# A change to a kernel

A Trainium2 kernel in Tile for eight cores. Each change is traced through the code before it is run; then its result is given, and at the end why.

## The inputs

From the reference program:

~~~python
kernel_name = 'mk_hybrid_d1_jaxref_r8_dc054c'
~~~

The reference program's inputs, by name, type and shape, before any split over the cores:

~~~text
L0_attn_a_x: bfloat16 [1, 2048, 128]
L0_attn_a_Wq: bfloat16 [128, 128]
L0_attn_a_Wk: bfloat16 [128, 128]
L0_attn_a_Wv: bfloat16 [128, 128]
L0_attn_a_Wo: bfloat16 [128, 128]
L0_attn_b_qkv_w: bfloat16 [128, 384]
L0_attn_b_qkv_b: bfloat16 [384]
L0_attn_b_out_w: bfloat16 [128, 128]
L0_attn_b_out_b: bfloat16 [128]
L0_ffn_ln1_g: bfloat16 [128]
L0_ffn_ln1_b: bfloat16 [128]
L0_ffn_Wqkv: bfloat16 [128, 384]
L0_ffn_bqkv: bfloat16 [384]
L0_ffn_Wo: bfloat16 [128, 128]
L0_ffn_bo: bfloat16 [128]
L0_ffn_ln2_g: bfloat16 [128]
L0_ffn_ln2_b: bfloat16 [128]
L0_ffn_gate_w: bfloat16 [128, 8]
L0_ffn_W1: bfloat16 [8, 128, 512]
L0_ffn_b1: bfloat16 [8, 512]
L0_ffn_W2: bfloat16 [8, 512, 128]
L0_ffn_b2: bfloat16 [8, 128]
L0_ffn_rW1: bfloat16 [128, 512]
L0_ffn_rb1: bfloat16 [512]
L0_ffn_rW2: bfloat16 [512, 128]
L0_ffn_rb2: bfloat16 [128]
L0_ffn_coef_w: bfloat16 [128, 2]
L0_ffn_coef_b: bfloat16 [2]
~~~

## The kernel

This version passes the check below. Parts that the changes do not touch are left out, as marked.

~~~python
import numpy as np
import concourse.bass as bass
import concourse.tile as tile
from concourse import mybir
from concourse.kernels.custom_comms.mesh import tile_mesh_allgather_device, tile_mesh_alltoall_device
F32 = mybir.dt.float32
F32R = mybir.dt.float32r
BF = mybir.dt.bfloat16
F16 = mybir.dt.float16
AF = mybir.ActivationFunctionType
ALU = mybir.AluOpType
AX = mybir.AxisListType
G8 = [list(range(8))]
SHIFT = 40.0
SCALE = float(1.0 / np.sqrt(8.0))
BIG = 3.0e38
VOFF = (0, 17, 51, 102)
def input_shard_spec():
    return {}
def _const_table():
    c = np.zeros((128, 512), np.float32)
    p = np.arange(128)
    c[:, 0:128] = np.eye(128)
    c[:, 128] = np.where(p // 32 == 2, -1.0, 0.0)
    c[:, 129] = np.where(p // 32 == 1, -1.0, 0.0)
    c[:, 224:228] = (p[:, None] < 96) & (p[:, None] % 32 // 8 == np.arange(4)[None, :])
    c[:, 130:146] = p[:, None] - 8.0 * np.arange(16)[None, :]
    c[:, 146:162] = (p[:, None] // 8 == np.arange(16)[None, :]).astype(np.float32)
    c[:, 162:178] = -0.5
# ... lines 30 to 39 left out
def _rank_table():
    t = np.zeros((8, 128, 16), np.float32)
    for r in range(8):
        t[r, :, 0] = r
        t[r, :, 1:9] = (np.arange(8) < r).astype(np.float32)[None, :]
    return t
def kernel(tc, ins, outs):
    nc = tc.nc
    I = {k.replace("L0_", ""): v for k, v in ins.items()}
# ... lines 49 to 52 left out
    V = nc.vector
    P = nc.gpsimd
    A = nc.scalar
    T = nc.tensor
    import contextlib
    es = contextlib.ExitStack()
    with es:
        cst = es.enter_context(tc.tile_pool(name="cst", bufs=1))
        wk = es.enter_context(tc.tile_pool(name="wk", bufs=2))
        pp = es.enter_context(tc.tile_pool(name="pp", bufs=3))
        psS = es.enter_context(tc.tile_pool(name="psS", bufs=2, space=bass.MemoryType.PSUM))
        psT = es.enter_context(tc.tile_pool(name="psT", bufs=2, space=bass.MemoryType.PSUM))
        psO = es.enter_context(tc.tile_pool(name="psO", bufs=2, space=bass.MemoryType.PSUM))
        def S():
            return psS.tile([128, 1024], F32, name="S", tag="S")
        def S5():
            return psT.tile([128, 512], F32, name="T", tag="T")
        xx = cst.tile([128, 4, 128], BF, name="xx")
# ... lines 71 to 75 left out
        ct = cst.tile([128, 512], F32, name="ct")
        nc.scalar.dma_start(out=ct[:], in_=ctab[:, :])
        rt = cst.tile([128, 16], F32, name="rt")
        nc.sync.dma_start(out=rt[:], in_=rtab[bass.ds(pid, 1), :, :].rearrange("e p f -> (e p) f"))
        wla = cst.tile([128, 4, 128], BF, name="wla")
        for n, k in enumerate(("Wq", "Wk", "Wv", "Wo")):
            nc.scalar.dma_start(out=wla[:, n, :], in_=I["attn_a_" + k][:, :])
        wqkv = cst.tile([128, 384], BF, name="wqkv")
        nc.sync.dma_start(out=wqkv[:], in_=I["ffn_Wqkv"][:, :])
        wof = cst.tile([128, 128], BF, name="wof")
        nc.sync.dma_start(out=wof[:], in_=I["ffn_Wo"][:, :])
        qkvw = cst.tile([128, 384], BF, name="qkvw")
        nc.sync.dma_start(out=qkvw[:], in_=I["attn_b_qkv_w"][:, :])
        outw = cst.tile([128, 128], BF, name="outw")
        nc.sync.dma_start(out=outw[:], in_=I["attn_b_out_w"][:, :])
        gw = cst.tile([128, 10], BF, name="gw")
        nc.sync.dma_start(out=gw[:, 0:8], in_=I["ffn_gate_w"][:, :])
        nc.sync.dma_start(out=gw[:, 8:10], in_=I["ffn_coef_w"][:, :])
        colb = cst.tile([128, 8], BF, name="colb")
# ... lines 95 to 97 left out
        brow = cst.tile([128, 1424], BF, name="brow")
# ... lines 99 to 110 left out
        w1 = cst.tile([128, 9, 512], BF, name="w1")
        w2 = cst.tile([128, 9, 4, 128], BF, name="w2")
        def load_experts(after):
            ld = []
            for e in range(0, 8, 2):
                ld.append(nc.sync.dma_start(out=w1[:, e : e + 2, :], in_=I["ffn_W1"][e : e + 2].rearrange("e d f -> d e f")))
                ld.append(nc.sync.dma_start(
                    out=w2[:, e : e + 2], in_=I["ffn_W2"][e : e + 2].rearrange("e (c p) d -> p e c d", p=128)))
            ld.append(nc.sync.dma_start(out=w1[:, 8, :], in_=I["ffn_rW1"][:, :]))
            ld.append(nc.sync.dma_start(out=w2[:, 8], in_=I["ffn_rW2"].rearrange("(c p) d -> p c d", p=128)))
            for d in ld:
                tc.add_manual_dep(d.ins, after.ins.name,
                                  mybir.DependencyInfo(mybir.DependencyClass.Sync, mybir.DependencyReason.DATA),
                                  reason="expert weights behind the first exchange")
        ident = ct[:, 0:128]
        sq, sk = ct[:, 128:129], ct[:, 129:130]
# ... lines 127 to 130 left out
        identb = cst.tile([128, 128], BF, name="identb")
        V.tensor_copy(identb[:], ident)
        zeros = cst.tile([128, 512], F16, name="zeros")
        V.memset(zeros[:], 0.0)
        ones = cst.tile([128, 128], F16, name="ones")
        V.memset(ones[:], 1.0)
        negc = cst.tile([128, 1], F32, name="negc")
        V.memset(negc[:], -SHIFT)
        cmask = cst.tile([128, 16], F32, name="cmask")
        V.tensor_scalar(cmask[:], ct[:, 130:146], rt[:, 0:1], BIG, op0=ALU.is_le, op1=ALU.mult)
        lmask = ct[:, 256:384]
        ohe = cst.tile([128, 9, 128], F16, name="ohe")
        colf = cst.tile([128, 8], F32, name="colf")
        g1c, b1c, g2c, b2c = (colf[:, n : n + 1] for n in range(4))
        bvx = cst.tile([128, 128], BF, name="bvx")
        hmb = cst.tile([128, 16], BF, name="hmb")
        pmb = cst.tile([128, 8], BF, name="pmb")
        wpad = {}
        for nm in ("ka", "qa", "kf", "qf", "bq"):
            t = cst.tile([128, 4, 128], BF, name="wp_" + nm)
            if nm in ("ka", "qa"):
                P.memset(t[:], 0.0)
            wpad[nm] = t
        def dup(dst, src, parts=128):
            V.tensor_copy(
                dst[:parts, :, 0:96].rearrange("p g (t x) -> p g t x", t=3),
                src.rearrange("p (g x) -> p g x", x=32).unsqueeze(2).to_broadcast([parts, 4, 3, 32]),
            )
# ... lines 159 to 163 left out
        wvo = cst.tile([128, 256], BF, name="wvo")
        V.tensor_copy(wvo[:], sw[:, 256:512])
        wva, woa = wvo[:, 0:128], wvo[:, 128:256]
        wvf = wqkv[:, 256:384]
        def late_consts():
            for nm in ("kf", "qf", "bq"):
                P.memset(wpad[nm][:], 0.0)
            dup(wpad["kf"], wqkv[:, 128:256])
            dup(wpad["qf"], wqkv[:, 0:128])
            dup(wpad["bq"], brow[0:1, BQ : BQ + 128], 1)
            V.tensor_copy(colf[:, 0:5], colb[:, 0:5])
            V.tensor_copy(bvx[:], colb[:, 4:5].to_broadcast([128, 128]))
            V.tensor_copy(ohe[:], ident[:, 0:9].unsqueeze(2).to_broadcast([128, 9, 128]))
            V.tensor_copy(hmb[:], hmask)
            V.tensor_copy(pmb[:], rt[:, 1:9])
        sets = []
        for n in range(3):
            k = cst.tile([128, 8, 4, 128], F16, name=f"K{n}")
            t = cst.tile([128, 8, 4, 170], F32R, name=f"V{n}")
            sets.append((k, t))
        def clear(n):
            t = sets[n][1][:].rearrange("p r g x -> p (r g) x")
            last = 0
            for i in range(4):
                f = VOFF[i] + 17 * i
                if f > last:
                    A.copy(t[:, :, last:f], zeros[:, 0:1].unsqueeze(2).to_broadcast([128, 32, f - last]))
                A.copy(t[:, :, f + 16 : f + 17], ones[:, 0:32].unsqueeze(2))
                last = f + 17
        def stats(x, n=1):
            mv = wk.tile([128, n, 2], F32, name="mv", tag=f"mv{n}")
            st = wk.tile([128, n, 6], F32, name="st", tag=f"st{n}")
            for k in range(n):
                V.bn_stats(st[:, k, :], x[:, k, :])
                V.bn_aggr(mv[:, k, :], st[:, k, :])
            return mv
        def rpow(mv, n, mul, add):
            v = wk.tile([128, n], F32, name="ve", tag=f"ve{n}")
            r = wk.tile([128, n], F32, name="rr", tag=f"rr{n}")
            P.tensor_scalar(v[:], mv[:, :, 1], mul, add, op0=ALU.mult, op1=ALU.add)
            P.tensor_tensor(r[:], v[:], nhalf[:, 0:n], op=ALU.pow)
            return r
        def norm(dst, x, mv, r, k=0):
            V.tensor_scalar(dst, x, mv[:, k, 0:1], r[:, k : k + 1], op0=ALU.subtract, op1=ALU.mult)
        def split(src, hi, lo, act=False):
            if act:
                A.copy(hi, src)
            else:
                V.tensor_copy(hi, src)
            V.tensor_tensor(lo, src, hi, op=ALU.subtract)
        def expand(dst, src, s, act=False):
            hi = wk.tile([128, 512], F16, name="hi", tag="exp")
            if act:
                A.copy(hi[:], src)
            else:
                V.tensor_copy(hi[:], src)
            V.scalar_tensor_tensor(dst, hi[:], s, src, op0=ALU.mult, op1=ALU.add)
        Qs = []
        for n in range(2):
            q = cst.tile([128, 4, 4, 128], F16, name=f"Q{n}")
            Qs.append(q)
        def qproj(Q, xh, xl, w, bias):
            s = S5()
            for g in range(4):
                o = s[:, 128 * g : 128 * g + 128]
                lw = w[:, g, :]
                T.matmul(o, lhsT=lw, rhs=xh, start=True, stop=False)
                T.matmul(o, lhsT=lw, rhs=xl, start=False, stop=bias is None)
                if bias is not None:
                    T.matmul(o, lhsT=bias[:, g, :], rhs=ones[:], start=False, stop=True)
            t = wk.tile([128, 4, 128], F16, name="qt", tag="qt", bufs=1)
            expand(t[:].rearrange("p g t -> p (g t)"), s[:], sq)
            for i in range(4):
                V.tensor_scalar(Q[:, :, i, :], t[:], ct[:, 224 + i : 225 + i], None, op0=ALU.mult)
        def kv_share(st, sh, wkp, wv, tag):
            K, Vt = st
            s = S5()
            for g in range(4):
                o = s[:, 128 * g : 128 * g + 128]
                T.matmul(o, lhsT=wkp[:, g, :], rhs=sh[:, 0, :], start=True, stop=False)
                T.matmul(o, lhsT=wkp[:, g, :], rhs=sh[:, 1, :], start=False, stop=True)
            kp = wk.tile([128, 512], F16, name="kp", tag="kp")
            expand(kp[:], s[:], sk)
            tile_mesh_allgather_device(
                tc, K[:].rearrange("p r g t -> p r (g t)"), kp[:], "R p f -> S p R f", replica_groups=G8)
            yield
            s = S5()
            o = s[:, 0:128]
            T.matmul(o, lhsT=sh[:, 0, :], rhs=wv, start=True, stop=False)
            T.matmul(o, lhsT=sh[:, 1, :], rhs=wv, start=False, stop=True)
            vp = wk.tile([128, 16, 2, 8], F16, name="vp", tag="vp")
            split(o.rearrange("p (h d) -> p h d", d=8), vp[:, :, 0, :], vp[:, :, 1, :])
            vg = wk.tile([128, 8, 256], F16, name="vg", tag="vg")
            tile_mesh_allgather_device(
                tc, vg[:], vp[:].rearrange("p h t d -> p (h t d)"), "R p f -> S p R f", replica_groups=G8)
            yield
            return vg
        def v_spread(st, vg):
            ins = None
            for i in range(4):
                f = VOFF[i] + 17 * i
                ins = V.tensor_copy(st[1][:, :, :, f : f + 16].rearrange("p r g x -> p (r g) x"),
                              vg[:].rearrange("p r (g i x) -> p (r g) i x", g=4, i=4)[:, :, i, :])
            yield
            return ins
        def newO():
            o = psO.tile([128, 512], F32, name="O", tag="O")
            T.matmul(o[:68, :], lhsT=zeros[:, 0:68], rhs=zeros[:], start=True, stop=False, skip_group_check=True)
            return o
        def pv(O, Vt, kb, g, i, rhs, c0, c1, last):
            T.matmul(
                O[: 17 * (i + 1), 128 * g + c0 : 128 * g + c1],
                lhsT=Vt[:, kb, g, VOFF[i] : VOFF[i] + 17 * (i + 1)],
                rhs=rhs,
                start=False,
                stop=last,
                skip_group_check=True,
            )
        class Flow:
            def __init__(self):
                self.fg, self.bg, self.prev = [], [], []
            def push(self, steps):
                self.fg.extend(steps)
            def start(self, gen, name="c", hi=False):
                ch = {"name": name, "hi": hi, "n": 0, "gen": gen, "wait": 0, "done": False, "val": None}
                self.bg.append(ch)
                return ch
            def adv(self, ch):
                if ch["wait"] > 0:
                    ch["wait"] -= 1
                    return
                ch["n"] += 1
                with nc.named_scope(f'{ch["name"]}_{ch["n"]}'), tc.high_priority() if ch["hi"] else contextlib.nullcontext():
                    try:
                        r = next(ch["gen"])
                    except StopIteration as e:
                        ch["done"], ch["val"] = True, e.value
                if ch["done"]:
                    self.bg.remove(ch)
                    return
                if isinstance(r, list):
                    self.fg[0:0] = r
                    ch["wait"] = len(r)
            def tick(self):
                if self.fg:
                    qk, rest = self.fg.pop(0)
                    s = qk()
                    self.prev.append(lambda: rest(s))
                    if len(self.prev) > 2:
                        self.prev.pop(0)()
                else:
                    while self.prev:
                        self.prev.pop(0)()
                    for ch in self.bg:
                        ch["wait"] = 0
                for ch in list(self.bg):
                    self.adv(ch)
            def drain(self, ch):
                while not ch["done"]:
                    self.tick()
                return ch["val"]
            def go(self, left=0):
                while len(self.fg) > left:
                    self.tick()
            def flush(self):
                self.go()
                while self.prev:
                    self.prev.pop(0)()
        fl = Flow()
        def seg(Q, st, O, last):
            K, Vt = st
            def mk(g, kp):
                def qk():
                    s = S()
                    for k in range(2):
                        T.matmul(s[:, 512 * k : 512 * k + 512], lhsT=K[:, 2 * kp + k, g, :], rhs=Q[:, g, :, :],
                                 start=True, stop=True)
                    pt = pp.tile([128, 1024], F32R, name="P", tag="P")
                    A.activation(pt[:], s[:], AF.Exp, bias=negc[:], scale=SCALE)
                    return pt
                def rest(pt):
                    for i in range(4):
                        for k in range(2):
                            c = 512 * k + 128 * i
                            pv(O, Vt, 2 * kp + k, g, i, pt[:, c : c + 128],
                               0, 128, last and g == 3 and kp == 3 and i == 3 and k == 1)
                return qk, rest
            return [mk(g, kp) for kp in range(4) for g in range(4)]
        def causal_steps(Q, O, st, kbs, base, fin):
            ws = [min(128, 128 - 16 * (kb - base)) for kb in kbs]
            units = []
            for kb, w in zip(kbs, ws):
                units += [(kb, w, g) for g in range(4)]
            steps, bank, used = [], [], 512
            for u in units:
                if used + 4 * u[1] > 512 or (bank and bank[-1][0] != u[0]):
                    bank, used = [], 0
                    if not steps or len(steps[-1]) == 2:
                        steps.append([])
                    steps[-1].append(bank)
                bank.append(u + (used,))
                used += 4 * u[1]
            def mk(banks, end):
                wide = [b[-1][3] + 4 * b[-1][1] for b in banks]
                def qk():
                    s = S()
                    for n, b in enumerate(banks):
                        for kb, w, g, c in b:
                            T.matmul(s[:, 512 * n + c : 512 * n + c + 4 * w], lhsT=st[0][:, kb % 8, g, :],
                                     rhs=Q[:, g, :, 128 - w : 128], start=True, stop=True)
                    pt = pp.tile([128, 1024], F32R, name="P", tag="P")
                    if len(banks) == 2 and wide[0] == wide[1]:
                        v = lambda t: t[:].rearrange("p (b c) -> p b c", b=2)[:, :, 0 : wide[0]]
                    else:
                        v = lambda t: t[:, 0 : 512 * (len(banks) - 1) + wide[-1]]
                    A.activation(v(pt), v(s), AF.Exp, bias=negc[:], scale=SCALE)
                    for n, b in enumerate(banks):
                        kb, w = b[0][0], b[0][1]
                        if kb >= base:
                            dg = pt[:, 512 * n : 512 * n + wide[n]].rearrange("p (a c) -> p a c", c=w)[:, :, 0:16]
                            V.tensor_tensor(dg, dg.bitcast(F32),
                                            cmask[:].unsqueeze(1).to_broadcast([128, wide[n] // w, 16]), op=ALU.min)
                    return pt
                def rest(pt):
                    for n, b in enumerate(banks):
                        for kb, w, g, c in b:
                            for i in range(4):
                                o = 512 * n + c + i * w
                                pv(O, st[1], kb % 8, g, i, pt[:, o : o + w], 128 - w, 128,
                                   end and n == len(banks) - 1 and g == 3 and i == 3)
                return qk, rest
            return [mk(b, fin and n == len(steps) - 1) for n, b in enumerate(steps)]
        def context(O):
            osb = wk.tile([68, 512], F32, name="osb", tag="osb", bufs=1)
            V.tensor_copy(osb[:], O[:68, :])
            yield 1
            s = S5()
            for g in range(4):
                T.matmul(s[:, 64 * g : 64 * g + 36], lhsT=osb[:, 128 * g : 128 * g + 128], rhs=sel, start=True, stop=True)
            t = s[:, 0:256].rearrange("p (g c) -> p g c", g=4)[:, :, 0:36].rearrange("p g (i c) -> p g i c", c=9)
            rs = wk.tile([128, 4, 4], F32, name="rs", tag="rs")
            V.reciprocal(rs[:], t[:, :, :, 8])
            c = wk.tile([128, 128], F32, name="ctx", tag="ctx")
            V.tensor_tensor(
                c[:].rearrange("p (g i d) -> p g i d", g=4, i=4), t[:, :, :, 0:8],
                rs[:].unsqueeze(3).to_broadcast([128, 4, 4, 8]), op=ALU.mult)
            yield 1
            s2 = S5()
            T.transpose(s2[:, 0:128], c[:], ident)
            ch = wk.tile([128, 2, 128], F16, name="ch", tag="ch")
            split(s2[:, 0:128], ch[:, 0, :], ch[:, 1, :])
            yield 1
            return ch
        def doubly(x, tag):
            mv = stats(x[:].unsqueeze(1))
            r = rpow(mv, 1, 1.0 + 1e-5, 1e-10)
            z = wk.tile([128, 128], F32, name="z", tag="z")
            norm(z[:], x[:], mv, r)
            yield 2
            s = S5()
            T.transpose(s[:, 0:128], z[:], ident)
            xg = wk.tile([128, 128], F32, name="xg", tag="xg")
            V.tensor_scalar(xg[:], s[:, 0:128], g1c, b1c, op0=ALU.mult, op1=ALU.add)
            sh = wk.tile([128, 2, 128], F16, name="sh", tag="sh")
            split(xg[:], sh[:, 0, :], sh[:, 1, :])
            return sh
        def unorm(x):
            mv = stats(x[:].unsqueeze(1))
            r = rpow(mv, 1, 1.0, 1e-5)
            u = wk.tile([128, 128], F32, name="u", tag="u", bufs=4)
            norm(u[:], x[:], mv, r)
            return u
        def ffn_tail(O, xres):
# ... lines 437 to 444 left out
            h = wk.tile([128, 128], F32, name="h", tag="h")
            V.tensor_tensor(h[:], o, u[:], op=ALU.add)
            acc = wk.tile([128, 128], F32, name="acc", tag="acc")
# ... lines 448 to 450 left out
            t = wk.tile([128, 128], F32, name="t", tag="t")
# ... lines 452 to 455 left out
            xt = wk.tile([128, 128], F32, name="xt", tag="xt")
            V.tensor_scalar(xt[:], s[:, 0:128], g2c, b2c, op0=ALU.mult, op1=ALU.add)
            xs = wk.tile([128, 2, 128], F16, name="xs", tag="xs")
# ... lines 459 to 465 left out
            lg = wk.tile([128, 10], F32, name="lg", tag="lg")
            V.tensor_copy(lg[:], o)
            mx = wk.tile([128, 2], F32, name="mx", tag="mx")
            V.tensor_reduce(mx[:, 0:1], lg[:, 0:8], axis=AX.X, op=ALU.max)
            V.tensor_reduce(mx[:, 1:2], lg[:, 8:10], axis=AX.X, op=ALU.max)
            d = wk.tile([128, 10], F32, name="d", tag="d")
            V.tensor_scalar(d[:, 0:8], lg[:, 0:8], mx[:, 0:1], None, op0=ALU.subtract)
            V.tensor_scalar(d[:, 8:10], lg[:, 8:10], mx[:, 1:2], None, op0=ALU.subtract)
            ex = wk.tile([128, 10], F32, name="ex", tag="ex")
            P.tensor_tensor(ex[:], econ, d[:], op=ALU.pow)
            sm = wk.tile([128, 2], F32, name="sm", tag="sm")
            V.tensor_reduce(sm[:, 0:1], ex[:, 0:8], axis=AX.X, op=ALU.add)
            V.tensor_reduce(sm[:, 1:2], ex[:, 8:10], axis=AX.X, op=ALU.add)
            ri = wk.tile([128, 2], F32, name="ri", tag="ri")
            V.reciprocal(ri[:], sm[:])
            gc = wk.tile([128, 2], F32, name="gc", tag="gc")
            V.tensor_scalar(gc[:], ex[:, 8:10], ri[:, 1:2], None, op0=ALU.mult)
            V.tensor_tensor(gc[:, 0:1], gc[:, 0:1], ri[:, 0:1], op=ALU.mult)
            w = wk.tile([128, 8], F32, name="w", tag="w")
            V.tensor_scalar(w[:], lg[:, 0:8], mx[:, 0:1], gc[:, 0:1], op0=ALU.is_equal, op1=ALU.mult)
            he = wk.tile([128, 36, 128], F16, name="he", tag="he", bufs=1)
            hf = he[:].rearrange("p u t -> p (u t)")
            w1f = w1[:].rearrange("p e f -> p (e f)")
            def mk(u0, n):
                def qk():
                    s = S()
                    for j in range(n):
                        k = (u0 + j) * 128
                        o = s[:, 128 * j : 128 * j + 128]
                        T.matmul(o, lhsT=w1f[:, k : k + 128], rhs=xs[:, 0, :], start=True, stop=False)
                        e, f = divmod(k, 512)
                        T.matmul(o, lhsT=brow[:, B1 + f : B1 + f + 128], rhs=ohe[:, e, :], start=False, stop=True)
                    A.activation(hf[:, u0 * 128 : (u0 + n) * 128], s[:, 0 : 128 * n], AF.Gelu)
                def rest(s):
                    pass
                return qk, rest
            yield [mk(u0, min(8, 36 - u0)) for u0 in range(0, 36, 8)]
            yield 1
            for e0, n in ((0, 4), (4, 4), (8, 1)):
                s = S5()
# ... lines 506 to 517 left out
        def first_parts(n):
            z = wk.tile([128, 128], F32, name="z", tag="z")
            mv, r = mvr[n // 2]
            norm(z[:], xx[:, n, :], mv, r, n % 2)
            s = S5()
            T.transpose(s[:, 0:128], z[:], ident)
            qs = wk.tile([128, 2, 128], F16, name="qs", tag="qs")
            split(s[:, 0:128], qs[:, 0, :], qs[:, 1, :])
            return qs
        def attn1_tail(O, h, st):
# ... lines 528 to 532 left out
            x1 = wk.tile([128, 128], F32, name="x1", tag="x1")
            V.tensor_tensor(x1[:], o, xo[:, h, :], op=ALU.add)
            sh = yield from doubly(x1, f"f1{h}")
            sx = cst.tile([128, 8, 32], F32, name=f"sx{h}")
# ... lines 537 to 542 left out
            rx = cst.tile([128, 8, 32], F32, name=f"rx{h}")
# ... lines 544 to 547 left out
        def own_x1(rx, h):
            rx2 = wk.tile([128, 16, 8], F32, name="rx2", tag="rx2")
            V.tensor_copy(rx2[:], rx[:, :, 0:16].rearrange("p r j -> p j r"))
            yield 1
            s = S5()
            T.transpose(s[:, 0:128], rx2[:].rearrange("p j r -> p (j r)"), ident)
            x1o = cst.tile([128, 128], F32, name=f"x1o{h}")
            V.tensor_copy(x1o[:], s[:, 0:128])
            yield
            return x1o
        def own_q(rx, h):
            qs = wk.tile([128, 2, 128], F16, name="qs", tag="qs")
            for t in range(2):
                V.tensor_copy(
                    qs[:, t, :].rearrange("p (j r) -> p j r", r=8),
                    rx[:, :, 16 + 8 * t : 24 + 8 * t].bitcast(F16).rearrange("p r j -> p j r"))
            yield 1
            q = Qs[h]
            qproj(q, qs[:, 0, :], qs[:, 1, :], wpad["qf"], wpad["bq"])
            yield
            return q
        def linear_local(x, h):
            mv = stats(x[:].unsqueeze(1))
            r = rpow(mv, 1, 1.0, 1e-5)
            z = wk.tile([128, 128], F32, name="z", tag="z")
            norm(z[:], x[:], mv, r)
            yield 2
            s = S5()
            T.transpose(s[:, 0:128], z[:], ident)
            xh = wk.tile([128, 128], F16, name="xlh", tag="xlh")
            V.tensor_copy(xh[:], s[:, 0:128])
            yield 1
            s = S5()
            for n in range(2):
                o = s[:, 128 * n : 128 * n + 128]
                T.matmul(o, lhsT=qkvw[:, 128 * n : 128 * n + 128], rhs=xh[:], start=True, stop=False)
                T.matmul(o, lhsT=brow[:, BLIN + 128 * n : BLIN + 128 * n + 128], rhs=ones[:], start=False, stop=True)
            t = S5()
            o = t[:, 0:256]
            T.matmul(o, lhsT=xh[:], rhs=qkvw[:, 128:384], start=True, stop=False)
            T.matmul(o, lhsT=ones[:], rhs=brow[:, BLIN + 128 : BLIN + 384], start=False, stop=True)
            mn = wk.tile([128, 384], F32, name="mn", tag="mn", bufs=1)
            V.tensor_scalar(mn[:, 0:256], s[:, 0:256], 0.0, None, op0=ALU.min)
            V.tensor_scalar(mn[:, 256:384], t[:, 0:128], 0.0, None, op0=ALU.min)
            em = wk.tile([128, 384], F32, name="em", tag="em", bufs=1)
            A.activation(em[:], mn[:], AF.Exp)
            qk = wk.tile([128, 384], BF, name="qkl", tag="qkl")
            V.scalar_tensor_tensor(qk[:, 256:384], t[:, 0:128], 0.0, em[:, 256:384], op0=ALU.max, op1=ALU.add)
            va = wk.tile([128, 16, 9], BF, name="va", tag="va")
            V.memset(va[:, :, 8:9], 1.0)
            V.tensor_copy(va[:, :, 0:8], t[:, 128:256].rearrange("p (h d) -> p h d", d=8))
            V.scalar_tensor_tensor(qk[:, 0:256], s[:, 0:256], 0.0, em[:, 0:256], op0=ALU.max, op1=ALU.add)
            yield 2
            s2 = S5()
            T.matmul(s2[:, 0:144], lhsT=qk[:, 256:384], rhs=va[:].rearrange("p h d -> p (h d)"), start=True, stop=True)
            cb = cst.tile([128, 16, 9], BF, name=f"cb{h}")
            V.tensor_tensor(cb[:], s2[:, 0:144].rearrange("p (h d) -> p h d", d=9),
                            hmask.unsqueeze(2).to_broadcast([128, 16, 9]), op=ALU.mult)
            gc = cst.tile([128, 8, 144], BF, name=f"gC{h}")
            tile_mesh_allgather_device(tc, gc[:], cb[:].rearrange("p h d -> p (h d)"), "R p f -> S p R f", replica_groups=G8)
            qxat = wk.tile([128, 2, 16, 128], BF, name="qxat", tag="he", bufs=1)
            qx, at = qxat[:, 0], qxat[:, 1]
            V.tensor_tensor(qx, qk[:, 0:128].unsqueeze(1).to_broadcast([128, 16, 128]),
                            hmb[:].unsqueeze(2).to_broadcast([128, 16, 128]), op=ALU.mult)
            yield 1
            for b in range(4):
                s = S5()
                T.matmul(s[:], lhsT=qk[:, 128:256], rhs=qx[:, 4 * b : 4 * b + 4, :], start=True, stop=True)
                V.tensor_tensor(at[:, 4 * b : 4 * b + 4, :], s[:].rearrange("p (h t) -> p h t", h=4),
                                lmask.unsqueeze(1).to_broadcast([128, 4, 128]), op=ALU.mult)
                yield
            return qk, va, at, gc
        def linear_tail(x, loc, prior, h):
            qk, va, at, gc = loc
            gm = wk.tile([128, 8, 144], BF, name="gm", tag="gm", bufs=1)
# ... lines 623 to 631 left out
            dn = wk.tile([128, 16], F32, name="dn", tag="dn")
            V.tensor_scalar(dn[:], sv[:, :, 8], 1e-6, None, op0=ALU.add)
            V.reciprocal(dn[:], dn[:])
            c = wk.tile([128, 128], F32, name="ctx", tag="ctx")
# ... lines 636 to 640 left out
            ch = wk.tile([128, 2, 128], F16, name="ch", tag="ch")
# ... lines 642 to 648 left out
            x3 = cst.tile([128, 128], F32, name=f"x3{h}")
# ... lines 650 to 653 left out
            qproj(q, sh[:, 0, :], sh[:, 1, :], wpad["qf"], wpad["bq"])
# ... lines 655 to 657 left out
        KV1, KV2 = (2, 0), (1, 2)
        ov = out.rearrange("o (h r p) d -> h p (o r) d", h=2, p=128)
        def f1_in(O, h):
            rx = yield from attn1_tail(O, h, sets[KV1[h]])
            q = yield from own_q(rx, h)
            x1o = yield from own_x1(rx, h)
            return q, x1o
        def mid(O, x1o, h, box):
            x2 = yield from ffn_tail(O, x1o)
            loc = yield from linear_local(x2, h)
            box[h] = loc[3]
            x3, q = yield from linear_tail(x2, loc, box[0] if h else None, h)
            return q, x3
        def last(O, x3, h):
            y = yield from ffn_tail(O, x3)
            yb = cst.tile([128, 128], BF, name=f"yb{h}")
            V.tensor_copy(yb[:], y[:])
            yg = wk.tile([128, 8, 128], BF, name="yg", tag="vg")
            tile_mesh_allgather_device(tc, yg[:], yb[:], "R p f -> S p R f", replica_groups=G8)
            nc.sync.dma_start(out=ov[h], in_=yg[:])
# ... lines 678 to 682 left out
        vga = []
        for h in range(2):
            vga.append(fl.drain(fl.start(kv_share(sets[h], first_parts(h), wpad["ka"], wva, f"a{h}"), f"k{h}")))
            qs = first_parts(2 + h)
            qproj(Qs[h], qs[:, 0, :], qs[:, 1, :], wpad["qa"], None)
        v0 = fl.drain(fl.start(v_spread(sets[0], vga[0]), "v0"))
        load_experts(v0)
        Oa = [newO(), newO()]
        for grp in ([0], [1], [2], [3], [4], [5], [6, 7]):
            fl.push(causal_steps(Qs[0], Oa[0], sets[0], grp, 0, grp == [6, 7]))
        fl.tick()
        clear(1)
        clear(2)
        p = fl.start(v_spread(sets[1], vga[1]), "v1")
        fl.go(4)
        late_consts()
        fl.go()
        for kb in range(8):
            fl.push(causal_steps(Qs[1], Oa[1], sets[0], [kb], 8, False))
        fl.tick()
        fl.tick()
        a = fl.start(f1_in(Oa[0], 0), "f1A")
        for grp in ([8], [9], [10], [11], [12], [13], [14, 15]):
            fl.push(causal_steps(Qs[1], Oa[1], sets[1], grp, 8, grp == [14, 15]))
        fl.go()
        fl.flush()
        b = fl.start(f1_in(Oa[1], 1), "f1B")
        q0, x10 = fl.drain(a)
        O0 = newO()
        fl.push(seg(q0, sets[KV1[0]], O0, False))
        q1, x11 = fl.drain(b)
        fl.push(seg(q0, sets[KV1[1]], O0, True))
        fl.go()
        O1 = newO()
        fl.push(seg(q1, sets[KV1[0]], O1, False) + seg(q1, sets[KV1[1]], O1, True))
        box = {}
        fl.tick()
        fl.tick()
        a = fl.start(mid(O0, x10, 0, box), "mA")
        fl.go()
        fl.flush()
        b = fl.start(mid(O1, x11, 1, box), "mB")
        q0, x30 = fl.drain(a)
        O0 = newO()
        fl.push(seg(q0, sets[KV2[0]], O0, False))
        q1, x31 = fl.drain(b)
        fl.push(seg(q0, sets[KV2[1]], O0, True))
        fl.go()
        O1 = newO()
        fl.push(seg(q1, sets[KV2[0]], O1, False) + seg(q1, sets[KV2[1]], O1, True))
        fl.tick()
        fl.tick()
        a = fl.start(last(O0, x30, 0), "lA")
        fl.go()
        fl.flush()
        b = fl.start(last(O1, x31, 1), "lB")
# ... lines 739 to 741 left out
~~~

## The check

Each version is built for the chip and then run in the instruction-level simulator with its race detector on. The run must end, and the outputs must be finite and agree with the reference within bounds. A version can fail by a data race, a semaphore race, a deadlock, NaN or inf, wrong values, a read of memory that it has not written, or a refusal by the build. The simulator fills memory that was never written with NaN and refuses most reads of bytes that still belong to an earlier tile. Tile gives a tile its slot at its first write; tiles of one tag take their slots in the order in which the code first writes them, while other ready work may be reordered; a deadlock over slots is found when the kernel is built.

## Change 1, to the kernel above

~~~diff
--- before.py
+++ after.py
@@ -11,7 +11,7 @@
 ALU = mybir.AluOpType
 AX = mybir.AxisListType
 G8 = [list(range(8))]
-SHIFT = 40.0
+SHIFT = 113.0
 SCALE = float(1.0 / np.sqrt(8.0))
 BIG = 3.0e38
 VOFF = (0, 17, 51, 102)
@@ -21,9 +21,9 @@
     c = np.zeros((128, 512), np.float32)
     p = np.arange(128)
     c[:, 0:128] = np.eye(128)
-    c[:, 128] = np.where(p // 32 == 2, -1.0, 0.0)
-    c[:, 129] = np.where(p // 32 == 1, -1.0, 0.0)
-    c[:, 224:228] = (p[:, None] < 96) & (p[:, None] % 32 // 8 == np.arange(4)[None, :])
+    m = p % 32
+    c[:, 128] = np.where((m >= 16) & (m < 24), -1.0, 0.0)
+    c[:, 129] = np.where((m >= 8) & (m < 16), -1.0, 0.0)
     c[:, 130:146] = p[:, None] - 8.0 * np.arange(16)[None, :]
     c[:, 146:162] = (p[:, None] // 8 == np.arange(16)[None, :]).astype(np.float32)
     c[:, 162:178] = -0.5
@@ -59,10 +59,10 @@
     with es:
         cst = es.enter_context(tc.tile_pool(name="cst", bufs=1))
         wk = es.enter_context(tc.tile_pool(name="wk", bufs=2))
-        pp = es.enter_context(tc.tile_pool(name="pp", bufs=3))
-        psS = es.enter_context(tc.tile_pool(name="psS", bufs=2, space=bass.MemoryType.PSUM))
-        psT = es.enter_context(tc.tile_pool(name="psT", bufs=2, space=bass.MemoryType.PSUM))
-        psO = es.enter_context(tc.tile_pool(name="psO", bufs=2, space=bass.MemoryType.PSUM))
+        pp = es.enter_context(tc.tile_pool(name="pp", bufs=4))
+        psS = es.enter_context(tc.tile_pool(name="psS", bufs=3, space=bass.MemoryType.PSUM))
+        psT = es.enter_context(tc.tile_pool(name="psT", bufs=1, space=bass.MemoryType.PSUM))
+        psO = es.enter_context(tc.tile_pool(name="psO", bufs=1, space=bass.MemoryType.PSUM))
         def S():
             return psS.tile([128, 1024], F32, name="S", tag="S")
         def S5():
@@ -134,8 +134,6 @@
         V.memset(zeros[:], 0.0)
         ones = cst.tile([128, 128], F16, name="ones")
         V.memset(ones[:], 1.0)
-        negc = cst.tile([128, 1], F32, name="negc")
-        V.memset(negc[:], -SHIFT)
         cmask = cst.tile([128, 16], F32, name="cmask")
         V.tensor_scalar(cmask[:], ct[:, 130:146], rt[:, 0:1], BIG, op0=ALU.is_le, op1=ALU.mult)
         lmask = ct[:, 256:384]
@@ -146,15 +144,17 @@
         hmb = cst.tile([128, 16], BF, name="hmb")
         pmb = cst.tile([128, 8], BF, name="pmb")
         wpad = {}
-        for nm in ("ka", "qa", "kf", "qf", "bq"):
-            t = cst.tile([128, 4, 128], BF, name="wp_" + nm)
-            if nm in ("ka", "qa"):
+        for nm in ("ka", "qa", "kf", "qf", "bq", "bqa", "bk"):
+            t = cst.tile([128, 16, 32], BF, name="wp_" + nm)
+            if nm in ("ka", "qa", "bqa", "bk"):
                 P.memset(t[:], 0.0)
             wpad[nm] = t
+        V.memset(wpad["bk"][0:1, :, 24:25], 1.0)
+        V.memset(wpad["bqa"][0:1, :, 24:25], -SHIFT)
         def dup(dst, src, parts=128):
             V.tensor_copy(
-                dst[:parts, :, 0:96].rearrange("p g (t x) -> p g t x", t=3),
-                src.rearrange("p (g x) -> p g x", x=32).unsqueeze(2).to_broadcast([parts, 4, 3, 32]),
+                dst[:parts, :, 0:24].rearrange("p h (t d) -> p h t d", t=3),
+                src.rearrange("p (h d) -> p h d", d=8).unsqueeze(2).to_broadcast([parts, 16, 3, 8]),
             )
         sw = S5()
         for n in range(4):
@@ -171,6 +171,7 @@
             dup(wpad["kf"], wqkv[:, 128:256])
             dup(wpad["qf"], wqkv[:, 0:128])
             dup(wpad["bq"], brow[0:1, BQ : BQ + 128], 1)
+            V.memset(wpad["bq"][0:1, :, 24:25], -SHIFT)
             V.tensor_copy(colf[:, 0:5], colb[:, 0:5])
             V.tensor_copy(bvx[:], colb[:, 4:5].to_broadcast([128, 128]))
             V.tensor_copy(ohe[:], ident[:, 0:9].unsqueeze(2).to_broadcast([128, 9, 128]))
@@ -218,30 +219,21 @@
             else:
                 V.tensor_copy(hi[:], src)
             V.scalar_tensor_tensor(dst, hi[:], s, src, op0=ALU.mult, op1=ALU.add)
-        Qs = []
-        for n in range(2):
-            q = cst.tile([128, 4, 4, 128], F16, name=f"Q{n}")
-            Qs.append(q)
-        def qproj(Q, xh, xl, w, bias):
+        Qs = [cst.tile([128, 4, 128], F16, name=f"Q{n}") for n in range(2)]
+        def padded(sh, w, bias):
             s = S5()
             for g in range(4):
                 o = s[:, 128 * g : 128 * g + 128]
-                lw = w[:, g, :]
-                T.matmul(o, lhsT=lw, rhs=xh, start=True, stop=False)
-                T.matmul(o, lhsT=lw, rhs=xl, start=False, stop=bias is None)
-                if bias is not None:
-                    T.matmul(o, lhsT=bias[:, g, :], rhs=ones[:], start=False, stop=True)
-            t = wk.tile([128, 4, 128], F16, name="qt", tag="qt", bufs=1)
-            expand(t[:].rearrange("p g t -> p (g t)"), s[:], sq)
-            for i in range(4):
-                V.tensor_scalar(Q[:, :, i, :], t[:], ct[:, 224 + i : 225 + i], None, op0=ALU.mult)
+                T.matmul(o, lhsT=w[:, 4 * g : 4 * g + 4, :], rhs=sh[:, 0, :], start=True, stop=False)
+                T.matmul(o, lhsT=w[:, 4 * g : 4 * g + 4, :], rhs=sh[:, 1, :], start=False, stop=False)
+                T.matmul(o, lhsT=bias[:, 4 * g : 4 * g + 4, :], rhs=ones[:], start=False, stop=True)
+            return s
+        def qproj(Q, sh, w, bias):
+            s = padded(sh, w, bias)
+            expand(Q[:].rearrange("p g t -> p (g t)"), s[:], sq)
         def kv_share(st, sh, wkp, wv, tag):
             K, Vt = st
-            s = S5()
-            for g in range(4):
-                o = s[:, 128 * g : 128 * g + 128]
-                T.matmul(o, lhsT=wkp[:, g, :], rhs=sh[:, 0, :], start=True, stop=False)
-                T.matmul(o, lhsT=wkp[:, g, :], rhs=sh[:, 1, :], start=False, stop=True)
+            s = padded(sh, wkp, wpad["bk"])
             kp = wk.tile([128, 512], F16, name="kp", tag="kp")
             expand(kp[:], s[:], sk)
             tile_mesh_allgather_device(
@@ -266,19 +258,25 @@
                               vg[:].rearrange("p r (g i x) -> p (r g) i x", g=4, i=4)[:, :, i, :])
             yield
             return ins
-        def newO():
-            o = psO.tile([128, 512], F32, name="O", tag="O")
-            T.matmul(o[:68, :], lhsT=zeros[:, 0:68], rhs=zeros[:], start=True, stop=False, skip_group_check=True)
-            return o
-        def pv(O, Vt, kb, g, i, rhs, c0, c1, last):
-            T.matmul(
-                O[: 17 * (i + 1), 128 * g + c0 : 128 * g + c1],
-                lhsT=Vt[:, kb, g, VOFF[i] : VOFF[i] + 17 * (i + 1)],
-                rhs=rhs,
-                start=False,
-                stop=last,
-                skip_group_check=True,
-            )
+        class Out:
+            def __init__(self):
+                self.t = None
+            def pv(self, Vt, kb, g, i, rhs, c0, c1):
+                if self.t is None:
+                    self.t = psO.tile([128, 512], F32, name="O", tag="O")
+                    T.matmul(self.t[:68, :], lhsT=zeros[:, 0:68], rhs=zeros[:], start=True, stop=False, skip_group_check=True)
+                T.matmul(
+                    self.t[: 17 * (i + 1), 128 * g + c0 : 128 * g + c1],
+                    lhsT=Vt[:, kb, g, VOFF[i] : VOFF[i] + 17 * (i + 1)],
+                    rhs=rhs,
+                    start=False,
+                    stop=False,
+                    skip_group_check=True,
+                )
+            def end(self):
+                T.matmul(self.t[:68, :], lhsT=zeros[:, 0:68], rhs=zeros[:], start=False, stop=True, skip_group_check=True)
+                self.sb = wk.tile([68, 512], F32, name="osb", tag="osb")
+                V.tensor_copy(self.sb[:], self.t[:68, :])
         class Flow:
             def __init__(self):
                 self.fg, self.bg, self.prev = [], [], []
@@ -309,15 +307,16 @@
                     qk, rest = self.fg.pop(0)
                     s = qk()
                     self.prev.append(lambda: rest(s))
-                    if len(self.prev) > 2:
+                    if len(self.prev) > 1:
                         self.prev.pop(0)()
                 else:
                     while self.prev:
                         self.prev.pop(0)()
                     for ch in self.bg:
                         ch["wait"] = 0
-                for ch in list(self.bg):
-                    self.adv(ch)
+                for n in range(2):
+                    for ch in list(self.bg):
+                        self.adv(ch)
             def drain(self, ch):
                 while not ch["done"]:
                     self.tick()
@@ -330,73 +329,52 @@
                 while self.prev:
                     self.prev.pop(0)()
         fl = Flow()
+        def step(Q, st, O, units, last, masked=()):
+            K, Vt = st
+            wide = [128 - c for _, c in units]
+            wt = 4 * sum(wide)
+            def qk():
+                ss = [S(), S()]
+                o = 0
+                for (kb, c), w in zip(units, wide):
+                    for g in range(4):
+                        for i in range(4):
+                            T.matmul(ss[i // 2][:, 512 * (i % 2) + o : 512 * (i % 2) + o + w],
+                                     lhsT=K[32 * i : 32 * i + 32, kb, g, :], rhs=Q[32 * i : 32 * i + 32, g, c:],
+                                     start=True, stop=True, skip_group_check=True)
+                        o += w
+                pts = []
+                for s in ss:
+                    pt = pp.tile([128, 1024], F32R, name="P", tag="P")
+                    v = lambda t: t[:].rearrange("p (b c) -> p b c", b=2)[:, :, 0:wt]
+                    A.activation(v(pt), v(s), AF.Exp, scale=SCALE)
+                    o = 0
+                    for (kb, c), w in zip(units, wide):
+                        if kb in masked:
+                            dg = v(pt)[:, :, o : o + 4 * w].rearrange("p b (g c) -> p b g c", c=w)[:, :, :, 0:16]
+                            V.tensor_tensor(dg, dg.bitcast(F32),
+                                            cmask[:].unsqueeze(1).unsqueeze(1).to_broadcast([128, 2, 4, 16]), op=ALU.min)
+                        o += 4 * w
+                    pts.append(pt)
+                return pts
+            def rest(pts):
+                for n, pt in enumerate(pts):
+                    for b in range(2):
+                        o = 512 * b
+                        for (kb, c), w in zip(units, wide):
+                            for g in range(4):
+                                O.pv(Vt, kb, g, 2 * n + b, pt[:, o : o + w], c, 128)
+                                o += w
+                if last:
+                    O.end()
+            return qk, rest
         def seg(Q, st, O, last):
-            K, Vt = st
-            def mk(g, kp):
-                def qk():
-                    s = S()
-                    for k in range(2):
-                        T.matmul(s[:, 512 * k : 512 * k + 512], lhsT=K[:, 2 * kp + k, g, :], rhs=Q[:, g, :, :],
-                                 start=True, stop=True)
-                    pt = pp.tile([128, 1024], F32R, name="P", tag="P")
-                    A.activation(pt[:], s[:], AF.Exp, bias=negc[:], scale=SCALE)
-                    return pt
-                def rest(pt):
-                    for i in range(4):
-                        for k in range(2):
-                            c = 512 * k + 128 * i
-                            pv(O, Vt, 2 * kp + k, g, i, pt[:, c : c + 128],
-                               0, 128, last and g == 3 and kp == 3 and i == 3 and k == 1)
-                return qk, rest
-            return [mk(g, kp) for kp in range(4) for g in range(4)]
-        def causal_steps(Q, O, st, kbs, base, fin):
-            ws = [min(128, 128 - 16 * (kb - base)) for kb in kbs]
-            units = []
-            for kb, w in zip(kbs, ws):
-                units += [(kb, w, g) for g in range(4)]
-            steps, bank, used = [], [], 512
-            for u in units:
-                if used + 4 * u[1] > 512 or (bank and bank[-1][0] != u[0]):
-                    bank, used = [], 0
-                    if not steps or len(steps[-1]) == 2:
-                        steps.append([])
-                    steps[-1].append(bank)
-                bank.append(u + (used,))
-                used += 4 * u[1]
-            def mk(banks, end):
-                wide = [b[-1][3] + 4 * b[-1][1] for b in banks]
-                def qk():
-                    s = S()
-                    for n, b in enumerate(banks):
-                        for kb, w, g, c in b:
-                            T.matmul(s[:, 512 * n + c : 512 * n + c + 4 * w], lhsT=st[0][:, kb % 8, g, :],
-                                     rhs=Q[:, g, :, 128 - w : 128], start=True, stop=True)
-                    pt = pp.tile([128, 1024], F32R, name="P", tag="P")
-                    if len(banks) == 2 and wide[0] == wide[1]:
-                        v = lambda t: t[:].rearrange("p (b c) -> p b c", b=2)[:, :, 0 : wide[0]]
-                    else:
-                        v = lambda t: t[:, 0 : 512 * (len(banks) - 1) + wide[-1]]
-                    A.activation(v(pt), v(s), AF.Exp, bias=negc[:], scale=SCALE)
-                    for n, b in enumerate(banks):
-                        kb, w = b[0][0], b[0][1]
-                        if kb >= base:
-                            dg = pt[:, 512 * n : 512 * n + wide[n]].rearrange("p (a c) -> p a c", c=w)[:, :, 0:16]
-                            V.tensor_tensor(dg, dg.bitcast(F32),
-                                            cmask[:].unsqueeze(1).to_broadcast([128, wide[n] // w, 16]), op=ALU.min)
-                    return pt
-                def rest(pt):
-                    for n, b in enumerate(banks):
-                        for kb, w, g, c in b:
-                            for i in range(4):
-                                o = 512 * n + c + i * w
-                                pv(O, st[1], kb % 8, g, i, pt[:, o : o + w], 128 - w, 128,
-                                   end and n == len(banks) - 1 and g == 3 and i == 3)
-                return qk, rest
-            return [mk(b, fin and n == len(steps) - 1) for n, b in enumerate(steps)]
+            return [step(Q, st, O, [(kb, 0)], last and kb == 7) for kb in range(8)]
+        def causal(Q, st, O):
+            return [step(Q, st, O, [(kb, 16 * kb) for kb in kbs], kbs[-1] == 7, kbs)
+                    for kbs in ((0,), (1,), (2,), (3,), (4, 5), (6, 7))]
         def context(O):
-            osb = wk.tile([68, 512], F32, name="osb", tag="osb", bufs=1)
-            V.tensor_copy(osb[:], O[:68, :])
-            yield 1
+            osb = O.sb
             s = S5()
             for g in range(4):
                 T.matmul(s[:, 64 * g : 64 * g + 36], lhsT=osb[:, 128 * g : 128 * g + 128], rhs=sel, start=True, stop=True)
@@ -501,8 +479,8 @@
                 return qk, rest
             yield [mk(u0, min(8, 36 - u0)) for u0 in range(0, 36, 8)]
             yield 1
-            for e0, n in ((0, 4), (4, 4), (8, 1)):
-                s = S5()
+            for e0, n in ((0, 8), (8, 1)):
+                s = S() if n > 1 else S5()
                 for j in range(n):
                     e = e0 + j
                     o = s[:, 128 * j : 128 * j + 128]
@@ -563,7 +541,7 @@
                     rx[:, :, 16 + 8 * t : 24 + 8 * t].bitcast(F16).rearrange("p r j -> p j r"))
             yield 1
             q = Qs[h]
-            qproj(q, qs[:, 0, :], qs[:, 1, :], wpad["qf"], wpad["bq"])
+            qproj(q, qs, wpad["qf"], wpad["bq"])
             yield
             return q
         def linear_local(x, h):
@@ -577,13 +555,13 @@
             xh = wk.tile([128, 128], F16, name="xlh", tag="xlh")
             V.tensor_copy(xh[:], s[:, 0:128])
             yield 1
-            s = S5()
+            s = S()
             for n in range(2):
                 o = s[:, 128 * n : 128 * n + 128]
                 T.matmul(o, lhsT=qkvw[:, 128 * n : 128 * n + 128], rhs=xh[:], start=True, stop=False)
                 T.matmul(o, lhsT=brow[:, BLIN + 128 * n : BLIN + 128 * n + 128], rhs=ones[:], start=False, stop=True)
-            t = S5()
-            o = t[:, 0:256]
+            t = s[:, 512:768]
+            o = t
             T.matmul(o, lhsT=xh[:], rhs=qkvw[:, 128:384], start=True, stop=False)
             T.matmul(o, lhsT=ones[:], rhs=brow[:, BLIN + 128 : BLIN + 384], start=False, stop=True)
             mn = wk.tile([128, 384], F32, name="mn", tag="mn", bufs=1)
@@ -651,7 +629,7 @@
             sh = yield from doubly(x3, f"f2{h}")
             vg = yield from kv_share(sets[KV2[h]], sh, wpad["kf"], wvf, f"f2{h}")
             q = Qs[h]
-            qproj(q, sh[:, 0, :], sh[:, 1, :], wpad["qf"], wpad["bq"])
+            qproj(q, sh, wpad["qf"], wpad["bq"])
             yield
             yield from v_spread(sets[KV2[h]], vg)
             return x3, q
@@ -680,61 +658,55 @@
             mv = stats(xx[:, 2 * h : 2 * h + 2], 2)
             mvr.append((mv, rpow(mv, 2, 1.0, 1e-5)))
         clear(0)
-        vga = []
-        for h in range(2):
-            vga.append(fl.drain(fl.start(kv_share(sets[h], first_parts(h), wpad["ka"], wva, f"a{h}"), f"k{h}")))
+        def piece_in(h):
+            vg = yield from kv_share(sets[h], first_parts(h), wpad["ka"], wva, f"a{h}")
             qs = first_parts(2 + h)
-            qproj(Qs[h], qs[:, 0, :], qs[:, 1, :], wpad["qa"], None)
-        v0 = fl.drain(fl.start(v_spread(sets[0], vga[0]), "v0"))
+            yield
+            qproj(Qs[h], qs, wpad["qa"], wpad["bqa"])
+            yield
+            return (yield from v_spread(sets[h], vg))
+        v0 = fl.drain(fl.start(piece_in(0), "k0"))
+        p = fl.start(piece_in(1), "k1")
+        with tc.issue_after(v0.ins):
+            late_consts()
         load_experts(v0)
-        Oa = [newO(), newO()]
-        for grp in ([0], [1], [2], [3], [4], [5], [6, 7]):
-            fl.push(causal_steps(Qs[0], Oa[0], sets[0], grp, 0, grp == [6, 7]))
-        fl.tick()
+        OA, OB = Out(), Out()
+        fl.push(causal(Qs[0], sets[0], OA))
+        fl.drain(p)
         clear(1)
         clear(2)
-        p = fl.start(v_spread(sets[1], vga[1]), "v1")
-        fl.go(4)
-        late_consts()
         fl.go()
-        for kb in range(8):
-            fl.push(causal_steps(Qs[1], Oa[1], sets[0], [kb], 8, False))
+        fl.push(seg(Qs[1], sets[0], OB, False))
         fl.tick()
-        fl.tick()
-        a = fl.start(f1_in(Oa[0], 0), "f1A")
-        for grp in ([8], [9], [10], [11], [12], [13], [14, 15]):
-            fl.push(causal_steps(Qs[1], Oa[1], sets[1], grp, 8, grp == [14, 15]))
+        a = fl.start(f1_in(OA, 0), "f1A")
+        fl.push(causal(Qs[1], sets[1], OB))
         fl.go()
         fl.flush()
-        b = fl.start(f1_in(Oa[1], 1), "f1B")
+        b = fl.start(f1_in(OB, 1), "f1B")
         q0, x10 = fl.drain(a)
-        O0 = newO()
-        fl.push(seg(q0, sets[KV1[0]], O0, False))
+        OA, OB = Out(), Out()
+        fl.push(seg(q0, sets[KV1[0]], OA, False))
         q1, x11 = fl.drain(b)
-        fl.push(seg(q0, sets[KV1[1]], O0, True))
+        fl.push(seg(q0, sets[KV1[1]], OA, True))
         fl.go()
-        O1 = newO()
-        fl.push(seg(q1, sets[KV1[0]], O1, False) + seg(q1, sets[KV1[1]], O1, True))
+        fl.push(seg(q1, sets[KV1[0]], OB, False) + seg(q1, sets[KV1[1]], OB, True))
         box = {}
         fl.tick()
-        fl.tick()
-        a = fl.start(mid(O0, x10, 0, box), "mA")
+        a = fl.start(mid(OA, x10, 0, box), "mA")
         fl.go()
         fl.flush()
-        b = fl.start(mid(O1, x11, 1, box), "mB")
+        b = fl.start(mid(OB, x11, 1, box), "mB")
         q0, x30 = fl.drain(a)
-        O0 = newO()
-        fl.push(seg(q0, sets[KV2[0]], O0, False))
+        OA, OB = Out(), Out()
+        fl.push(seg(q0, sets[KV2[0]], OA, False))
         q1, x31 = fl.drain(b)
-        fl.push(seg(q0, sets[KV2[1]], O0, True))
+        fl.push(seg(q0, sets[KV2[1]], OA, True))
         fl.go()
-        O1 = newO()
-        fl.push(seg(q1, sets[KV2[0]], O1, False) + seg(q1, sets[KV2[1]], O1, True))
+        fl.push(seg(q1, sets[KV2[0]], OB, False) + seg(q1, sets[KV2[1]], OB, True))
         fl.tick()
-        fl.tick()
-        a = fl.start(last(O0, x30, 0), "lA")
+        a = fl.start(last(OA, x30, 0), "lA")
         fl.go()
         fl.flush()
-        b = fl.start(last(O1, x31, 1), "lB")
+        b = fl.start(last(OB, x31, 1), "lB")
         fl.drain(a)
         fl.drain(b)
~~~

### Trace

1. Hunks in diff order.
- `SHIFT` 40 → 113. `ct` columns 128/129 follow `p % 32`; columns 224:228 go.
- `pp` 3 → 4 slots, `psS` 2 → 3, `psT` 2 → 1, `psO` 2 → 1.
- `negc` goes.
- `wpad` becomes [128,16,32], with new `bqa` and `bk`; `dup` goes per head; a `bq` memset enters `late_consts`.
- `Qs` shrinks to [128,4,128]; `padded` and a new `qproj` replace the old projection.
- `newO`/`pv` become class `Out`, whose `end` writes `osb`.
- `tick` keeps one pending `rest` and calls `adv` on every chain twice.
- `step`, `seg` and `causal` replace the score code with 32-row matmuls.
- `context` reads `O.sb`; the ffn second layer loops over (0,8),(8,1) with an `S()` tile; `linear_local` puts `t` in the second bank of one `S()`.
- The driver uses `piece_in`, `issue_after` and lazy `Out`.

2. PSUM space. `S` is 4 KiB per partition, so 2 banks: 3*2 = 6, plus 1 for `psT` and 1 for `psO`, makes 8. That is exactly the eight banks the Trainium skill gives for PSUM. SBUF: `pp` +4 KiB, `osb` +2, `wpad` +2, `qt` -1, `Qs` -6, about +1 KiB net; the total cannot be formed.

3. Does the new row layout compute the same score? `dup` fills x = 0..23 as three copies of 8 dims. For Q, rows 16..23 get `hi*(-1)+src`, the low part; for K, rows 8..15 do. The row products are hi*hi, hi*lo, lo*hi. Row 24 is 1 in K (`bk`) and -113 in Q. -113*0.35355 = -39.95, close to the old -40, and softmax normalises the difference away. Rows 25..31 stay zero from the memsets. The bias lhsT spans 128 partitions, but only row 0 is nonzero, against `ones`, so the sum is right. `bq` is zeroed, dup'd, then set at 24, all in `late_consts`, which is emitted before any use of `wpad["bq"]`.

4. Do the row tiles collide in a bank? `ss[i // 2][:, 512 * (i % 2) + o : ...]` with rows `32 * i`: i=0 takes bank 0 of the first tile, i=1 its bank 1, i=2 and 3 the banks of the second. The Trainium skill's PSUM page warns against two row tiles writing one bank; each bank here has one row tile. The two operands both start at partition 32i.

5. Widths. kbs=(0,): w=128, wt=512. (3,): w=80, wt=320. (4,5): 64+48, wt=448. (6,7): 32+16, wt=192. Every column below wt in each bank is written before Exp reads `v(s)`. `rest` walks b, then kb, g with the same `o`, and PV columns c..128 match the old 128-w..128. The mask view is [128,2,4,16], three free dims, the same rank as the reciprocal multiply in `context`.

6. Slots for `P` and `S`. Trip n: `qk(n)` writes two `P`; pending are the two of n-1; `rest(n-2)` was emitted in trip n-1. So 4 slots suffice. `S`: trip n holds two, trip n+1 takes the third and then waits for trip n's first Exp, which needs only earlier work. No cycle is visible.

7. `psO` with one slot. Is `OA.end` emitted before `OB`'s first `pv`? After `fl.go()` one `rest` may be pending; `fl.tick()` runs `qk` of OB, then pops that `rest`, which calls `O.end()` and copies to `osb`. OB's first `pv` comes a trip later. `f1_in(OA, 0)` starts after that tick, so `O.sb` exists. The later hand-overs use `tick` or `flush` the same way.

8. `clear(1)` now comes after `v_spread(sets[1])`. Does it wipe V data? It writes 16, 17:34, 50, 51:85, 101, 102:153, 169; the data sits at 0:16, 34:50, 85:101, 153:169. Disjoint. `late_consts` behind `v0.ins` forms no cycle, since `v0` needs nothing from it.

9. `psT` with one slot. Printed users such as `context`, `doubly`, `first_parts` and `padded` have their tile read before the next is taken. `linear_local` needed two at once; it now uses `S()` with `t = s[:, 512:768]`, so that pair no longer wants two `psT` slots.

10. Doubled `adv`. What counts in trips? `adv` does `ch["wait"] -= 1` per call, and a yielded list sets `ch["wait"] = len(r)` after `self.fg[0:0] = r`. The wait was one per tick, matched to one `fg.pop(0)` per tick. Now it drops by 2 per tick while still only one step is popped.

11. By hand for `yield [mk(u0, min(8, 36 - u0)) for u0 in range(0, 36, 8)]`: five steps, writing `he` units 0-7, 8-15, 16-23, 24-31, 32-35.
Case A, list yielded in the first pass of tick t: second pass wait 4. Tick t+1: step 0, wait 2. Tick t+2: step 1, wait 0. Tick t+3: step 2 emitted, first pass resumes to `yield 1` (the integer is ignored), second pass enters `for e0, n in ((0, 8), (8, 1))`. Only units 0..23 are written; experts 0..7 need units 0..31.
Case B, list yielded in the second pass: t+1 leaves 3, t+2 leaves 1, t+3 (step 2) reaches 0 and then `yield 1`. Tick t+4: step 3, then the first pass enters the loop with units 0..31 written. Expert 8 needs units 32..35, written only by step 4 in t+5. With no yield, or one, between the two iterations, its matmuls are emitted in t+4.

12. Can anything rescue the order? `fg` is not empty in those ticks, so the `ch["wait"] = 0` branch is not what matters. Tile orders by traced accesses: a read traced before the write gets no dependency on it, and the later Gelu is merely ordered behind the read. The body of the second-layer loop is left out, so its exact reads and yields are unseen. The passing code had the full five-tick wait plus one, so the loop likely consumes `he`; only several unseen yields inside it could help, and in case A they would have to sit inside the expert loop.

13. What bytes are read? `he` has `bufs=1`, and the first `mid` chain ("mA") is the first user of tag "he". The part of the tile not yet reached by a Gelu was never written. It holds the NaN fill; in later uses the slot still holds bytes of `qxat` or of an earlier `he`.

14. Weighing. The score layout, row tiles, slots and `Out` hand-over close. The one fault found is the halved wait, met at the first ffn tail on every schedule because it is fixed at trace time. The forecast is a read of unwritten `he` bytes.

Verdict before the run: it reads memory that it has not written, or goes out of bounds (chance of passing: 8 in 100).

### Result

The version read memory that it had not written, or went out of bounds.

~~~text
concourse.bass_interp.WorkerFailure: Worker process crashed during simulation: 1 (exit code 1), 2 (exit code 1), 3 (exit code 1), 4 (exit code 1), 5 (exit code 1), 6 (exit code 1), 7 (exit code 1), 8 (exit code 1)
Worker 1 raised RuntimeError: Attempt to read data for sbuf tensor he_2430 (id: 220) accessed memory that's uninitialized
(The other workers' errors are in this exception's `raised`, and on stderr.)
~~~

## Trying a fix

Steps 10, 11 and 13 found it: `he_2430`, uninitialized when read, is `he`, with fewer than its 36 units written. The wait of `len(r)` = 5 must count both `adv` calls of each tick; doubling it where it is set keeps the doubled advance.

~~~diff
--- before.py
+++ after.py
@@ -302,5 +302,5 @@
                 if isinstance(r, list):
                     self.fg[0:0] = r
-                    ch["wait"] = len(r)
+                    ch["wait"] = 2 * len(r)
             def tick(self):
                 if self.fg:
~~~

A list yielded in the first pass now waits 9, 7, 5, 3, 1 and resumes in the second pass of t+5, after step 4 was popped; yielded in the second pass it resumes in t+6. Either way all 36 units are emitted first. No space is added. Chain progress per foreground step changes a little, which could expose a slot cycle over the single `he` or `psT` slot; faults in left-out lines or in accuracy may also have been hidden. Chance of passing: 70 in 100.

The patched version passed the check.

The run confirms that with `2 * len(r)` no unwritten `he` is read and the outputs agree; the patched version was not run on a chip. The patch cures the fault and keeps `for n in range(2):`. It gives up only resuming a list's chain before its steps are emitted. The pass covers all hunks together, so none is proven alone, and the slot-cycle risk named in the forecast did not show.

## Why change 1 failed

The rule comes from the code: a chain that yields a list may read what those steps write only after `tick` has popped every step that writes it. Before the change one `adv` call per tick matched one `fg.pop(0)`, so `len(r)` was the right wait. The refusal comes from the message. A chip would be harmed too: the second-layer matmuls of the last experts are issued ahead of the activations that produce their operand, so they would use stale bytes (not run).

The trace in hindsight. The forecast was right. Steps 10 and 11 decided it, and step 13 named the tile. Step 11's two cases recount correctly: 24 units are written before the loop in one, 32 in the other. Step 12 rested on the left-out loop body, and the message settles that doubt. The patched version's pass supports the slot, layout and PSUM closures in the simulator only.

To carry over. When a change makes a scheduler advance its chains more often per tick, recount every wait measured in those advances against the steps actually issued, because Tile takes dependencies from the order in which the code is traced.
